# Completion tracking of the slot scatter moved from two parity semaphores to four serialised lanes

A Trainium2 kernel in raw Bass, reviewed for correctness before it was run.

## The reference

~~~python
import numpy as np
import jax
import jax.numpy as jnp
def _softmax(x, axis=-1):
    return jax.nn.softmax(x, axis=axis)
def _gelu(x):
    return jax.nn.gelu(x, approximate=True)
def _silu(x):
    return jax.nn.silu(x)
def _sigmoid(x):
    return jax.nn.sigmoid(x)
def _layernorm(x, axis=-1, eps=1e-05):
    m = jnp.mean(x, axis=axis, keepdims=True)
    v = jnp.var(x, axis=axis, keepdims=True)
    return (x - m) / jnp.sqrt(v + eps)
def _scatter_add(tgt, idx, src, axis=0):
    return tgt.at[idx].add(src)
def _segment_sum(src, seg, n):
    return jax.ops.segment_sum(src, seg, n)
kernel_name = 'mk_sandwich_d1_jaxref_r8_afa092'
def setup_inputs(seed: int=0):
    np.random.seed(seed)
    _w = jnp.asarray
    def _L0_attn_setup():
        import jax, jax.numpy as jnp
        import numpy as np
        B, S, E, H = (4, 512, 128, 16)
        D = E // H
        def _phi(x):
            return jax.nn.elu(x) + 1.0
        key = jax.random.key(seed)
        k1, k2, k3 = jax.random.split(key, 3)
        x = jax.random.normal(k1, (B, S, E), dtype=jnp.float32)
        W_qkv = jax.random.normal(k2, (E, 3 * E), dtype=jnp.float32) * E ** (-0.5)
        b_qkv = jnp.zeros((3 * E,), dtype=jnp.float32)
        W_proj = jax.random.normal(k3, (E, E), dtype=jnp.float32) * E ** (-0.5)
        b_proj = jnp.zeros((E,), dtype=jnp.float32)
        return {'x': x, 'W_qkv': W_qkv, 'b_qkv': b_qkv, 'W_proj': W_proj, 'b_proj': b_proj}
    _L0_attn_in = _L0_attn_setup()
    def _L0_ffn_setup():
        import jax, jax.numpy as jnp
        import numpy as np
        EPS = 1e-05
        LN_EPS = 1e-05
        NUM_EXPERTS = 8
        TOP_K = 2
        HIDDEN = 128
        INTER = 256
        def _swiglu(x, wg, wu, wd):
            return jax.nn.silu(x @ wg) * (x @ wu) @ wd
        key = jax.random.key(seed)
        ks = jax.random.split(key, 10)
        B, S, H, I, E = (8, 512, HIDDEN, INTER, NUM_EXPERTS)
        std_h = 1.0 / np.sqrt(H)
        std_i = 1.0 / np.sqrt(I)
        return {'x': jax.random.normal(ks[0], (B, S, H), dtype=jnp.float32), 'ln_scale': jnp.ones((H,), dtype=jnp.float32), 'ln_bias': jnp.zeros((H,), dtype=jnp.float32), 'gate_w': jax.random.normal(ks[1], (E, H), dtype=jnp.float32) * 0.01, 'Wg': jax.random.normal(ks[2], (E, H, I), dtype=jnp.float32) * std_h, 'Wu': jax.random.normal(ks[3], (E, H, I), dtype=jnp.float32) * std_h, 'Wd': jax.random.normal(ks[4], (E, I, H), dtype=jnp.float32) * std_i, 'sWg': jax.random.normal(ks[5], (H, I), dtype=jnp.float32) * std_h, 'sWu': jax.random.normal(ks[6], (H, I), dtype=jnp.float32) * std_h, 'sWd': jax.random.normal(ks[7], (I, H), dtype=jnp.float32) * std_i}
    _L0_ffn_in = _L0_ffn_setup()
    _d = {'L0_attn_x': _L0_attn_in['x'], 'L0_attn_W_qkv': _L0_attn_in['W_qkv'], 'L0_attn_b_qkv': _L0_attn_in['b_qkv'], 'L0_attn_W_proj': _L0_attn_in['W_proj'], 'L0_attn_b_proj': _L0_attn_in['b_proj'], 'L0_ffn_ln_scale': _L0_ffn_in['ln_scale'], 'L0_ffn_ln_bias': _L0_ffn_in['ln_bias'], 'L0_ffn_gate_w': _L0_ffn_in['gate_w'], 'L0_ffn_Wg': _L0_ffn_in['Wg'], 'L0_ffn_Wu': _L0_ffn_in['Wu'], 'L0_ffn_Wd': _L0_ffn_in['Wd'], 'L0_ffn_sWg': _L0_ffn_in['sWg'], 'L0_ffn_sWu': _L0_ffn_in['sWu'], 'L0_ffn_sWd': _L0_ffn_in['sWd']}
    _x0 = _d['L0_attn_x']
    _d['L0_attn_x'] = jax.random.normal(jax.random.fold_in(jax.random.key(seed), 1), (8, 1024, 128), dtype=_x0.dtype)
    del _x0
    return _d
def reference(L0_attn_x, L0_attn_W_qkv, L0_attn_b_qkv, L0_attn_W_proj, L0_attn_b_proj, L0_ffn_ln_scale, L0_ffn_ln_bias, L0_ffn_gate_w, L0_ffn_Wg, L0_ffn_Wu, L0_ffn_Wd, L0_ffn_sWg, L0_ffn_sWu, L0_ffn_sWd):
    def _L0_attn_ref(x, W_qkv, b_qkv, W_proj, b_proj):
        import jax, jax.numpy as jnp
        import numpy as np
        B, S, E, H = (4, 512, 128, 16)
        D = E // H
        def _phi(x):
            return jax.nn.elu(x) + 1.0
        b, s, _ = x.shape
        qkv = (x @ W_qkv + b_qkv).reshape(b, s, 3, H, D)
        q, k, v = (qkv[:, :, 0], qkv[:, :, 1], qkv[:, :, 2])
        pq, pk = (_phi(q), _phi(k))
        kv = jnp.einsum('bshd,bshm->bhmd', pk, v)
        z = 1.0 / (jnp.einsum('bshd,bhd->bsh', pq, pk.sum(axis=1)) + 1e-06)
        attn = jnp.einsum('bshd,bhmd,bsh->bshm', pq, kv, z)
        attn = attn.reshape(b, s, H * D)
        _proj = attn @ W_proj + b_proj
        return attn
    def _L0_ffn_ref(x, ln_scale, ln_bias, gate_w, Wg, Wu, Wd, sWg, sWu, sWd):
        import jax, jax.numpy as jnp
        import numpy as np
        EPS = 1e-05
        LN_EPS = 1e-05
        NUM_EXPERTS = 8
        TOP_K = 2
        HIDDEN = 128
        INTER = 256
        def _swiglu(x, wg, wu, wd):
            return jax.nn.silu(x @ wg) * (x @ wu) @ wd
        B, S, H = x.shape
        xf = x.reshape(-1, H)
        mu = jnp.mean(xf, axis=-1, keepdims=True)
        var = jnp.var(xf, axis=-1, keepdims=True)
        xn = (xf - mu) * jax.lax.rsqrt(var + LN_EPS) * ln_scale + ln_bias
        logits = xn @ gate_w.T
        probs = jax.nn.softmax(logits, axis=-1)
        tk_probs, tk_idx = jax.lax.top_k(probs, TOP_K)
        tk_probs = tk_probs / (jnp.sum(tk_probs, axis=-1, keepdims=True) + EPS)
        onehot = tk_idx[..., None] == jnp.arange(NUM_EXPERTS)[None, None, :]
        w = jnp.sum(tk_probs[..., None] * onehot.astype(tk_probs.dtype), axis=1)
        out = _swiglu(xf, sWg, sWu, sWd)
        for e in range(NUM_EXPERTS):
            out = out + w[:, e:e + 1] * _swiglu(xf, Wg[e], Wu[e], Wd[e])
        return out.reshape(B, S, H)
    x = L0_attn_x
    x = x + _layernorm(_L0_attn_ref(_layernorm(x, axis=-1), L0_attn_W_qkv, L0_attn_b_qkv, L0_attn_W_proj, L0_attn_b_proj), axis=-1)
    x = x + _layernorm(_L0_ffn_ref(_layernorm(x, axis=-1), L0_ffn_ln_scale, L0_ffn_ln_bias, L0_ffn_gate_w, L0_ffn_Wg, L0_ffn_Wu, L0_ffn_Wd, L0_ffn_sWg, L0_ffn_sWu, L0_ffn_sWd), axis=-1)
    return x
_drawn_inputs = setup_inputs
def setup_inputs(seed=0):
    import zlib
    import numpy as np
    out = dict(_drawn_inputs(seed))
    spreads = {'L0_attn_b_qkv': (0.0, 0.1),
     'L0_attn_b_proj': (0.0, 0.1),
     'L0_ffn_ln_scale': (1.0, 0.2),
     'L0_ffn_ln_bias': (0.0, 0.1)}
    factors = {}
    for name, (base, spread) in spreads.items():
        noise = np.random.default_rng([zlib.crc32(name.encode()), seed]).standard_normal(out[name].shape)
        drawn = base * np.exp(spread * noise) if base else spread * noise
        out[name] = jnp.asarray(drawn.astype(out[name].dtype))
    for name, factor in factors.items():
        out[name] = (out[name] * factor).astype(out[name].dtype)
    return out
~~~

## The kernel before

This version passed the check below.

Parts that the change does not touch are left out, as marked.

~~~python
import concourse.bass as bass
from concourse import mybir
from contextlib import ExitStack
P = 128
E = 128
B, S = 8, 1024
NT = S // P
HEADS, D = 16, 8
INTER = 256
IC = INTER // P
NE = 8
TOK = B * S
CAP = TOK + P
ROW = E + 4
UNITS = 2 * TOK // P + NE
SLOTS = NE * CAP + NE * P
PADS = 2 * (NE * P + NE * P)
C_AHEAD = 3
C_ADD_AT = (11, 12)
POOL_ADDS = 6
C_GROUPS = ((0, 2, 8), (2, 2, 8), (4, 2, 8), (6, 1, 5), (7, 1, 5))
QU = 8
GROUPS = UNITS // QU
HALF = QU // 2
LN_EPS = 1e-5
EPS = 1e-5
SHIFT = 17
XNORM_AT = (12, 13, 14, 15, 16, 17, 18, 19, 24, 25, 26, 27, 28, 29, 30, 31, 32, 33, 34, 35, 36, 37, 38, 39, 40, 41, 42, 43, 44, 45, 46, 47, 48)
PHI_AT = (21, 23, 27, 30, 33, 35, 39)
WEIGHTS_AT = (23, 25, 28, 29, 33, 34, 36)
ROUTER_AT = (36, 43, 44, 45, 46, 47, 49, 50, 51, 52, 53, 54, 55, 56, 57, 58, 59, 60, 61, 62, 63, 65, 66, 67, 68, 69, 70, 71, 72, 73, 74)
PRODUCTS_AT = (50, 59, 74, 81)
SLOTS_AT = (75, 76, 77, 80)
XN_DVE = 1
RANK_AT = 4
SETUP_AT = (17, 22, 23, 24, 25, 26, 27, 28, 29, 30, 31, 32)
FIRST_XNORM = 3
STAGES = 7
LATE = 2
LATE_EARLY = 3
LATE_EARLY_AT = (23, 33)
COUNT_AT = 5
TABLE_AT = 4
PACK_AT = 5
XNT_AT = 6
Q_AT = 6
XN_AT = 5
DVE_PAIR = 252
KEEP = 2 * NT * E + NT
def program(nc, x, w_qkv, b_qkv, w_proj, b_proj, ln_scale, ln_bias, gate_w, wg, wu, wd, swg, swu, swd, out):
    f32, f32r, bf16, i32 = mybir.dt.float32, mybir.dt.float32r, mybir.dt.bfloat16, mybir.dt.int32
    ALU, ACT, AX = mybir.AluOpType, mybir.ActivationFunctionType, mybir.AxisListType
    ds = bass.ds
    x_v = x.rearrange("b (p t) f -> b p (t f)", t=NT)
    out_v = out.rearrange("b (p t) f -> b p (t f)", t=NT)
    slots_dram = nc.dram_tensor("slots_dram", (SLOTS, ROW), f32, kind="Internal").ap()
    routed_dram = nc.dram_tensor("routed_dram", (2 * TOK + PADS, E), f32, kind="Internal").ap()
    routed_v = routed_dram[0:2 * TOK, :].rearrange("(b p t) f -> b p (t f)", b=B, p=P)
    ctx = ExitStack()
    with ctx:
        def sb(name, shape, dt=f32):
            return ctx.enter_context(nc.sbuf_tensor(name, shape, dt))
        def pb(name):
            return ctx.enter_context(nc.psum_tensor(name, [P, 512], f32))
        def sem(name):
            return ctx.enter_context(nc.semaphore(name))
# ... lines 67 to 96 left out
        gu_stage = keep[:, B - 2:B, 0:NE // 2 * 2 * INTER]
        u_row = [sb(f"u_row{i}", [P, NT, ROW]) for i in range(2)]
        slot_i = [sb(f"slot_i{i}", [P, 2 * NT], i32) for i in range(2)]
        spare_rows = u_row[1]
        xn = sb("xn", [P, NT, E])
        xnT = sb("xnT", [P, S])
# ... lines 103 to 152 left out
        hidT = sb("hidT", [P, 2, INTER])
        xb = u_row[0]
        yb = att
        xbT = [sb("xbT_hi", [P, 2, P], f32r), sb("xbT_lo", [P, 2, P], f32r)]
# ... lines 157 to 193 left out
        setup = sem("setup")
        setup_ps = sem("setup_ps")
        attn_ps, xnT_ps, q_ps, kv_ps, sum_ps = sem("attn_ps"), sem("xnT_ps"), sem("q_ps"), sem("kv_ps"), sem("sum_ps")
        uT_ps, logit_ps, rank_ps = sem("uT_ps"), sem("logit_ps"), sem("rank_ps")
        gu_ps, ht_ps, y_ps, xbT_ps = sem("gu_ps"), sem("ht_ps"), sem("y_ps"), sem("xbT_ps")
        cnt_ps = sem("cnt_ps")
        sgate_ps, sup_ps, sy_ps = sem("sgate_ps"), sem("sup_ps"), sem("sy_ps")
        xnT_sb, q_exp, kv_exp, uT_sb, r_done = sem("xnT_sb"), sem("q_exp"), sem("kv_exp"), sem("uT_sb"), sem("r_done")
        xbT_hi = sem("xbT_hi")
        ssilu, sy_sb = sem("ssilu"), sem("sy_sb")
        silu, ht_sb, y_sb = sem("silu"), sem("ht_sb"), sem("y_sb")
        y_normed = sem("y_normed")
        pool_added = sem("pool_added")
        u_norm, x_norm = sem("u_norm"), sem("x_norm")
        u_dve, u_act, xn_dve, xn_act = sem("u_dve"), sem("u_act"), sem("xn_dve"), sem("xn_act")
        logit_read, rank_read = sem("logit_read"), sem("rank_read")
        dve = sem("dve")
        sp_passed = sem("sp_passed")
        dve_passed, pool_passed = sem("dve_passed"), sem("pool_passed")
        att_sb, pq_sb, pk_sb, kvm_sb = sem("att_sb"), sem("pq_sb"), sem("pk_sb"), sem("kvm_sb")
        x1_done = sem("x1_done")
        r_ready, oh_ready, slots_ready, rc_ready = sem("r_ready"), sem("oh_ready"), sem("slots_ready"), sem("rc_ready")
        hid_sb, xbT_lo, yi_sb = sem("hid_sb"), sem("xbT_lo"), sem("yi_sb")
        w_split = sem("w_split")
        shid_sb = sem("shid_sb")
        pads_ready, table_ready = sem("pads_ready"), sem("table_ready")
        res_ready = sem("res_ready")
        scattered = [sem("scattered0"), sem("scattered1")]
        pads_in = sem("pads_in")
        xb_in = [sem("xb_in0"), sem("xb_in1")]
        y_out = [sem("y_out0"), sem("y_out1")]
        stored = sem("stored")
        y0_in, y1_in = [sem(f"y0_in{b}") for b in range(B)], [sem(f"y1_in{b}") for b in range(B)]
        def of(b, n, k=0):
            return b * n + k
        def is_int(b):
            return isinstance(b, int)
        def late(b):
            return is_int(b) and b >= B - LATE
        def uT_at(b):
            return xnT if is_int(b) and b == B - 1 else uT
        def kept(b, a, z):
            return keep[:, ds(b, 1), a:z].rearrange("p b n -> p (b n)")
        def schedule(eng, step):
            for s in range(3):
                step(s, s % 2)
            with eng.Fori(0, (B - 4) // 2) as j:
                step(j * 2 + 3, 1)
                step(j * 2 + 4, 0)
            for s in range(B - 1, B + 2):
                step(s, s % 2)
        def has(b):
            return not is_int(b) or 0 <= b < B
        block = ctx.enter_context(nc.Block())
        @block.sync
        def _(sp):
# ... lines 250 to 258 left out
            sp.dma_start(ln_sc[:, :], ln_scale.rearrange("(f a) -> f a", a=1)).then_inc(w_loaded, 16)
            sp.dma_start(ln_bi[:, :], ln_bias.rearrange("(f a) -> f a", a=1)).then_inc(w_loaded, 16)
            load_x(1)
            sp.dma_start(swgu[:, 0:INTER], swg).then_inc(sw_loaded, 16)
            sp.dma_start(swgu[:, INTER:2 * INTER], swu).then_inc(sw_loaded, 16)
            sp.dma_start(swdn[:, :].rearrange("p (c n) -> p c n", c=IC), swd.rearrange("(c p) n -> p c n", p=P)).then_inc(sw_loaded, 16)
            for h in range(2):
                e = slice(h * NE // 2, (h + 1) * NE // 2)
                stage = gu_stage[:, h, :].rearrange("p (e n) -> p e n", e=NE // 2)
                sp.dma_start(stage[:, :, 0:INTER], wg[e, :, :].rearrange("e p n -> p e n")).then_inc(ew_loaded, 16)
                sp.dma_start(stage[:, :, INTER:2 * INTER], wu[e, :, :].rearrange("e p n -> p e n")).then_inc(ew_loaded, 16)
            for e in range(NE):
                sp.dma_start(wdn[:, e, :].rearrange("p (c n) -> p c n", c=IC), wd[e, :, :].rearrange("(c p) n -> p c n", p=P)).then_inc(ew_loaded, 16)
            sp.wait_ge(consts, 1)
            sp.dma_start(slots_dram[NE * CAP:SLOTS, :].rearrange("(p e) n -> p (e n)", p=P),
                         spare_rows[:, :, :].rearrange("p e n -> p (e n)")).then_inc(spare_in, 16)
            for b in range(2, B):
                if b == B - 2:
                    sp.wait_ge(w_split, 4)
                load_x(b)
            sp.wait_ge(pads_ready, 1)
            for e in range(NE):
                row = sp.value_load(pad_i[0:1, e:e + 1], min_val=0, max_val=NE * CAP - P)
                sp.dma_start(slots_dram[ds(row, P), :], pad_rows[:, e, :]).then_inc(pads_in, 16)
            sp.wait_ge(table_ready, 1)
            sp.wait_ge(pads_in, 16 * NE)
            sp.wait_ge(spare_in, 16)
            for i in range(2):
                sp.wait_ge(scattered[i], 16 * 2 * NT * (B // 2))
            def load_unit(n, i):
                row = sp.value_load(unit_row[0:1, ds(n, 1)], min_val=0, max_val=SLOTS - P)
                sp.dma_start(xb[:, i, :], slots_dram[ds(row, P), :]).then_inc(xb_in[i // HALF], 16)
            for i in range(QU):
                load_unit(i, i)
            with sp.Fori(1, GROUPS) as j:
                for i in range(QU):
                    if i % HALF == 0:
                        sp.wait_ge(yi_sb, of(j, 2, i // HALF - 1))
                        sp.sem_inc(sp_passed, 1)
                    sp.wait_ge(xbT_ps, of(j, QU, i - QU + 1))
                    load_unit(j * QU + i, i)
            for b in range(B):
                if b < POOL_ADDS:
                    sp.wait_ge(pool_added, b + 1)
                else:
                    sp.wait_ge(res_ready, b - POOL_ADDS + 1)
                sp.dma_start(out_v[b, :, :], kept(b, 0, NT * E)).then_inc(stored, 16)
            sp.wait_ge(stored, 16 * B)
        @block.gpsimd
        def _(pool):
            g = nc.gpsimd
            n = [0]
            def link(ins):
                n[0] += 1
                ins.then_inc(setup, 1)
            link(g.memset(ident[:, :], 0.0))
# ... lines 315 to 326 left out
                link(g.memset(region[:, e:e + 1], float(e * CAP)))
            for i in range(QU):
                link(g.memset(powers[:, i:i + 1], float(NE ** i)))
            link(g.memset(unit_e[:, 0:2], 0.0))
            link(g.iota(tok2[:, :].rearrange("p (b t) -> p b t", b=B), [[2 * S, B], [2, NT]], base=0, channel_multiplier=2 * NT, allow_small_or_imprecise_dtypes=True))
            link(g.iota(unit_no[:, :], [[1, UNITS]], base=0, channel_multiplier=0, allow_small_or_imprecise_dtypes=True))
            pool.wait_ge(setup, n[0])
            link(g.affine_select(out=ident[:, :], in_=ident[:, :], compare_op=ALU.not_equal, fill=1.0, base=0, pattern=[[-1, P]], channel_multiplier=1))
            link(g.affine_select(out=tri[:, :], in_=tri[:, :], compare_op=ALU.is_gt, fill=0.0, base=0, pattern=[[1, P]], channel_multiplier=-1))
            link(g.affine_select(out=lower8[:, :, :], in_=lower8[:, :, :], compare_op=ALU.is_ge, fill=0.0, base=0, pattern=[[1, NE], [-1, NE]], channel_multiplier=0))
            link(g.affine_select(out=head_mask[:, :], in_=head_mask[:, :], compare_op=ALU.is_ge, fill=0.0, base=0, pattern=[[-D, HEADS]], channel_multiplier=1))
            link(g.iota(pad_rows[:, :, E:E + 1], [[2 * P, NE], [0, 1]], base=2 * TOK, channel_multiplier=2, allow_small_or_imprecise_dtypes=True))
            link(g.iota(spare_rows[:, :, E:E + 1], [[2, NE], [0, 1]], base=2 * TOK + 2 * NE * P, channel_multiplier=2 * NE, allow_small_or_imprecise_dtypes=True))
            pool.wait_ge(setup, n[0])
            g.affine_select(out=head_mask[:, :], in_=head_mask[:, :], compare_op=ALU.is_ge, fill=0.0, base=D - 1, pattern=[[D, HEADS]], channel_multiplier=-1).then_inc(consts, 1)
            pool.wait_ge(ew_loaded, 16 * (4 + NE))
            halves = [(gu_stage[:, h, :], [w[:, h * NE // 2:(h + 1) * NE // 2, :].rearrange("p e n -> p (e n)") for w in wgu]) for h in range(2)]
            for stage, (hi, _) in halves:
                g.tensor_copy(hi, stage).then_inc(w_split, 1)
            pool.wait_ge(w_split, 2)
            for stage, (hi, lo) in halves:
                g.tensor_tensor(lo, stage, hi.bitcast(f32), ALU.subtract).then_inc(w_split, 1)
            def scatter(k, par):
                pool.wait_ge(slots_ready, of(k, 1, 1))
                pool.sem_inc(pool_passed, 1)
                for t in range(NT):
                    for c in range(2):
                        g.indirect_dma_start(slots_dram, bass.IndirectOffsetOnAxis(ap=slot_i[par][:, c * NT + t:c * NT + t + 1], axis=0),
                                             u_row[par][:, t, :], None).then_inc(scattered[par], 16)
            with pool.Fori(0, B // 2) as j:
                scatter(j * 2, 0)
                scatter(j * 2 + 1, 1)
            def scatter_y(n_, i, half):
                pool.wait_ge(y_sb, n_ + 1)
                pool.wait_ge(yi_sb, half)
                pool.sem_inc(pool_passed, 1)
                g.indirect_dma_start(routed_dram, bass.IndirectOffsetOnAxis(ap=yi[:, i:i + 1], axis=0), yb[:, i, :], None).then_inc(y_out[i // HALF], 16)
            with pool.Fori(0, GROUPS) as j:
                for i in range(QU):
                    scatter_y(j * QU + i, i, j * 2 + (i // HALF + 1))
            for i in range(2):
                pool.wait_ge(y_out[i], 16 * HALF * (GROUPS))
            def add_rows(b, c, in_):
                pool.dma_start(kept(b, NT * E, 2 * NT * E).rearrange("p (t n) -> p t n", n=E), routed_v[b, :, :].rearrange("p (t c n) -> p t c n", c=2, n=E)[:, :, c, :],
                               accum_op=ALU.add).then_inc(in_[b], 16)
            for b in range(C_AHEAD):
                add_rows(b, 0, y0_in)
            for b in range(B):
                pool.wait_ge(y0_in[b], 16)
                add_rows(b, 1, y1_in)
                if b + C_AHEAD < B:
                    add_rows(b + C_AHEAD, 0, y0_in)
            for b in range(POOL_ADDS):
                pool.wait_ge(y_normed, b + 1)
                g.tensor_tensor(kept(b, 0, NT * E), kept(b, 0, NT * E), kept(b, NT * E, 2 * NT * E), ALU.add).then_inc(pool_added, 1)
        @block.tensor
        def _(pe):
# ... lines 384 to 417 left out
            def queries(f):
                for i in range(2):
                    pe.wait_ge(xnT_sb, of(f, 2, i + 1))
                    if not is_int(f) or f > 0:
                        pe.wait_ge(att_sb, of(f, 4, i - 1))
                    mm(bank_p[i][:, :], bias_bf[:, 0:E], ones_bf[:, :], start=True, stop=False)
# ... lines 424 to 441 left out
            def shared(m, par, stage):
                half = 1 if stage in (3, 5, 6) else 0
                H = m * 2 + half
                k = par * 2 + half
                first = is_int(m) and m == 0 and half == 0
                def gate_up(c, which):
                    bank = ring[(k + 2 * c + which) % 4]
# ... lines 449 to 459 left out
                if stage in (2, 5):
                    gate_up(1, 0)
                    if not first:
                        pe.wait_ge(sy_sb, of(m, 2, half))
                    gate_up(1, 1)
# ... lines 465 to 470 left out
            def transpose_u(k, par, uses):
                for i in uses:
                    pe.wait_ge(u_act if i else u_dve, of(k, 1, 1))
                    if i == 1 and has(k + 1):
                        pe.wait_ge(kvm_sb, of(k, 1, 2))
                    for t in range(4 * i, 4 * i + 4):
                        last = nc.tensor.transpose(bank_t[1 - i][:, (t % 4) * P:(t % 4 + 1) * P], u_row[par][:, t, 0:E], ident[:, :])
                    last.then_inc(uT_ps, 1)
            def logits(k):
# ... lines 480 to 492 left out
            def step(s, par):
                m = s - 1
                if has(s):
                    keys_values(s)
                if is_int(s) and s == B:
                    late_stages(0, LATE_EARLY)
                if has(m):
                    transpose_u(m, 1 - par, range(1))
                if has(s):
                    attn(s, range(2))
                own = has(m) and not late(m)
                for stage in range(STAGES):
                    if own:
                        shared(m, 1 - par, stage)
                    if stage < 2 and has(s):
                        attn(s, range(stage + 2, stage + 3))
                    if stage == 1 and has(m):
                        transpose_u(m, 1 - par, range(1, 2))
                        logits(m)
                    if has(m) and stage == RANK_AT:
                        ranks(m)
                    if has(s + 1) and stage == XNT_AT:
                        transpose_xn(s + 1)
                    if has(s + 1) and stage == Q_AT:
                        queries(s + 1)
            def late_stages(a, z):
# ... lines 519 to 555 left out
            def group(j, first, final):
                e = group_experts()
                for i in range(QU):
                    n_ = j * QU + i
                    if not (final and i == QU - 1):
                        transpose_x(j, i + 1)
                    pe.wait_ge(xbT_lo, n_ + 1)
                    for a, b_ in ((1, 0), (0, 0), (0, 1)):
                        last = mm(bank_g[i % 2][:, :], xbT[a][:, i % 2, :], wgu[b_][:, ds(e[i], 1), :].rearrange("p e n -> p (e n)"), start=a == 1, stop=b_ == 1)
                    last.then_inc(gu_ps, 1)
                    if i == PACK_AT and not final:
                        load_pack(j + 1)
                    if not first or i >= 2:
                        down(n_ - 2, i % 2, e[i - 2])
                    if not first or i >= 1:
                        hid_t(n_ - 1, (i + 1) % 2)
                return e
            load_pack(0)
            transpose_x(0, 0)
            NJ = GROUPS
            group(0, True, False)
            with pe.Fori(1, NJ - 1) as j:
                group(j, False, False)
            e = group(NJ - 1, False, True)
# ... lines 580 to 583 left out
        def _(act):
            A = nc.scalar.activation
# ... lines 586 to 604 left out
            def u_of(k, par):
                act.wait_ge(u_norm, of(k, 1, 1))
                for t in range(NT // 2, NT):
                    ins = A(u_row[par][:, t, 0:E], kept(k, t * E, (t + 1) * E), ACT.Identity, bias=nb_u[:, t:t + 1], scale=r_u[:, t:t + 1])
                ins.then_inc(u_act, 1)
            def xn_of(f, par):
# ... lines 611 to 620 left out
            def step(s, par):
                if has(s - 2) and not late(s - 2):
                    router_exp(s - 2)
                if has(s):
                    exps(s)
                k = s - 1
                if is_int(s) and s == B:
                    late_stages(0, LATE_EARLY)
                if has(k):
                    u_of(k, 1 - par)
                    uT_of(k, 0)
                if is_int(k) and k == B - 1:
                    uT_of(k, 1)
                    router_exp(k)
                    late_stages(LATE_EARLY, LATE * STAGES)
                    return
                own = has(k) and not late(k)
                for stage in range(STAGES):
                    if own:
                        shared(k, 1 - par, stage)
                    if has(k) and stage == 1:
                        uT_of(k, 1)
                        if late(k):
                            router_exp(k)
                    if has(s + 1) and stage == XN_AT:
                        xn_of(s + 1, 1 - par)
                    if has(s + 1) and stage == XNT_AT:
                        xnT_of(s + 1)
            def shared(m, par, stage):
                half = 1 if stage in (3, 5, 6) else 0
                k = par * 2 + half
                if stage in (0, 2, 3, 5):
                    c = 1 if stage in (2, 5) else 0
                    act.wait_ge(sgate_ps, of(m, 4, 2 * half + c + 1))
                    if not (is_int(m) and m == 0 and half == 0):
                        act.wait_ge(shid_sb, of(m, 4, 2 * half + c - 1))
                    A(act_s[:, c, :], ring[(k + 2 * c) % 4][:, :], ACT.Silu).then_inc(ssilu, 1)
# ... lines 658 to 670 left out
            def y_of(n_, i, j, first):
                act.wait_ge(y_ps, n_ + 1)
                if not first:
                    act.wait_ge(y_out[i // HALF], (j - (1 if i >= QU - 2 else 0)) * 16 * HALF)
                A(yb[:, i, :], bank_h[i % 2][:, INTER:INTER + E], ACT.Copy, scale=yw[:, i:i + 1]).then_inc(y_sb, 1)
            def unit(j, i, first, y_first):
                n_ = j * QU + i
                x_hi(n_ + 1, (i + 1) % 2)
                silu_of(n_, i % 2)
                if not first or i >= 2:
                    y_of(n_ - 2, (i - 2) % QU, j, y_first)
                if not first or i >= 1:
                    ht_of(n_ - 1, (i - 1) % 2)
            x_hi(0, 0)
            for i in range(QU):
                unit(0, i, True, True)
            for i in range(QU):
                unit(1, i, False, i < 2)
            with act.Fori(2, GROUPS - 1) as j:
                for i in range(QU):
                    unit(j, i, False, False)
            J = GROUPS - 1
# ... lines 693 to 709 left out
        def _(dv):
            v = nc.vector
            base, n = [0], [0]
            def inc(ins):
                n[0] += 1
                ins.then_inc(dve, 1)
                return n[0]
            def wait(k=None):
                dv.wait_ge(dve, base[0] + (n[0] if k is None else k))
            def link(ins):
                inc(ins)
# ... lines 721 to 735 left out
            def stats(src, st, mv, ve, tiles=NT):
# ... lines 737 to 739 left out
                wait(k)
                dv.sem_inc(dve_passed, 1)
                for t in range(tiles):
                    k = inc(v.bn_aggr(mv[:, t, :], st[:, t, :]))
                    yield
                wait(k)
                k = inc(v.tensor_scalar(ve, mv[:, 0:tiles, 1], LN_EPS, None, ALU.add))
                yield
                wait(k)
# ... lines 749 to 752 left out
            def weights_setup():
                dv.wait_ge(consts, 1)
                dv.wait_ge(w_loaded, 16 * 7)
                inc(v.tensor_scalar(gate_s[:, :], gate_t[:, :], ln_sc[:, 0:1], None, ALU.mult))
                v.tensor_scalar(ln_bi_w[:, :], ones[:, :], ln_bi[:, 0:1], None, ALU.mult).then_inc(setup_ps, 1)
                c = inc(v.tensor_scalar(bias3[0:3, 0:2 * E], bias3[0:3, 0:2 * E], 1.0, None, ALU.add))
                yield
                for i in range(3):
# ... lines 761 to 775 left out
            def phi(f):
# ... lines 777 to 788 left out
                v.tensor_tensor(kvm[:, 0:E].rearrange("p (h m) -> p h m", m=D), bank_t[0][:, 0:E].rearrange("p (h m) -> p h m", m=D),
                                head_mask[:, :].unsqueeze(2).to_broadcast([P, HEADS, D]), ALU.mult)
                v.tensor_scalar(kvm[:, E:E + HEADS], head_mask[:, :], bank_t[0][:, E:E + 1], None, ALU.mult).then_inc(kvm_sb, 1)
                yield
            def hidden(n_, i):
                dv.wait_ge(silu, n_ + 1)
                v.tensor_tensor(hid[:, i, :], act_g[:, i, :], bank_g[i][:, INTER:2 * INTER], ALU.mult).then_inc(hid_sb, 1)
            def products(m, par):
                for half in range(2):
                    for c in range(2):
                        count = of(m, 4, 2 * half + c + 1)
                        dv.wait_ge(ssilu, count)
                        dv.wait_ge(sup_ps, count)
                        if not (is_int(m) and m == 0):
                            dv.wait_ge(sy_ps, of(m, 2, half - 1))
                        v.tensor_tensor(hid_s[:, half, c, :], act_s[:, c, :], ring[(par * 2 + half + 2 * c + 1) % 4][:, :], ALU.mult).then_inc(shid_sb, 1)
                        yield
            def attention(f):
                for i in range(4):
                    dv.wait_ge(attn_ps, of(f, 4, i + 1))
                    a = bank_p[i % 2][:, :].rearrange("p (h n) -> p h n", h=2)
                    c = inc(v.tensor_scalar(zt[:, i % 2, :, :], a[:, :, E:E + HEADS], 1e-6, None, ALU.add))
                    yield
                    wait(c)
                    c = inc(v.reciprocal(zr[:, i % 2, :, :], zt[:, i % 2, :, :]))
                    yield
                    wait(c)
                    for h in range(2):
                        last = v.tensor_tensor(att[:, 2 * i + h, :].rearrange("p (h m) -> p h m", m=D), a[:, h, 0:E].rearrange("p (h m) -> p h m", m=D),
                                               zr[:, i % 2, h, :].unsqueeze(2).to_broadcast([P, HEADS, D]), ALU.mult)
                    last.then_inc(att_sb, 1)
                    yield
                dv.wait_ge(att_sb, of(f, 4, 4))
            def residual(k, par):
                x1 = kept(k, 0, NT * E).rearrange("p (t n) -> p t n", n=E)
                for t in range(NT):
                    last = v.scalar_tensor_tensor(out=x1[:, t, :], in0=att[:, t, :], scalar=r_ax[:, t:t + 1], in1=kept(k, t * E, (t + 1) * E), op0=ALU.mult, op1=ALU.add)
                    if t < NT - 1:
                        yield
                last.then_inc(x1_done, 1)
                v.scalar_tensor_tensor(out=kept(k, 2 * NT * E, KEEP), in0=mv_a[:, :, 0], scalar=-1.0, in1=r_ax[:, 0:NT], op0=ALU.mult, op1=ALU.mult)
                yield
                dv.wait_ge(x1_done, of(k, 1, 1))
                dv.sem_inc(dve_passed, 1)
                yield from stats(lambda t: x1[:, t, :], st_a, mv_u, ve_u[:, :])
                yield from rsqrt(r_u[:, :], ve_u[:, :], nt_u[:, :])
                if is_int(k) and k == 1:
                    dv.wait_ge(spare_in, 16)
                    dv.wait_ge(w_split, 4)
                if not is_int(k) or k >= 2:
                    dv.wait_ge(scattered[par], (k - par) * (8 * 2 * NT))
                v.scalar_tensor_tensor(out=nb_u[:, :], in0=mv_u[:, :, 0], scalar=-1.0, in1=r_u[:, :], op0=ALU.mult, op1=ALU.mult).then_inc(u_norm, 1)
                yield
                for t in range(NT // 2):
                    last = v.tensor_scalar(u_row[par][:, t, 0:E], x1[:, t, :], mv_u[:, t, 0:1], r_u[:, t:t + 1], ALU.subtract, ALU.mult)
                    if t < NT // 2 - 1:
                        yield
                last.then_inc(u_dve, 1)
                yield
            def att_norm(f):
                yield from stats(lambda t: att[:, t, :], st_a, mv_a, ve[:, 0:NT])
                yield from rsqrt(r_ax[:, 0:NT], ve[:, 0:NT], nt_[:, 0:NT])
            def x_norm_of(g, par):
                r = r_ax[:, NT:2 * NT]
                dv.wait_ge(x_loaded[par], (g - par) * 8 + 16)
                dv.sem_inc(dve_passed, 1)
                yield from stats(lambda t: kept(g, t * E, (t + 1) * E), st_1, mv_1, ve[:, NT:2 * NT])
                yield from rsqrt(r, ve[:, NT:2 * NT], nt_[:, NT:2 * NT])
                if not is_int(g) or g > 0:
                    dv.wait_ge(xnT_ps, of(g, 2))
                v.scalar_tensor_tensor(out=nb_x[:, :], in0=mv_1[:, :, 0], scalar=-1.0, in1=r, op0=ALU.mult, op1=ALU.mult).then_inc(x_norm, 1)
                yield
                for t in range(XN_DVE):
                    last = v.tensor_scalar(xn[:, t, :], kept(g, t * E, (t + 1) * E), mv_1[:, t, 0:1], r_ax[:, NT + t:NT + t + 1], ALU.subtract, ALU.mult)
                    if t < XN_DVE - 1:
                        yield
                last.then_inc(xn_dve, 1)
                yield
# ... lines 867 to 871 left out
            def router(m, par):
# ... lines 873 to 877 left out
                wait(c)
                c = inc(v.tensor_scalar(ve_4[:, :], ve_4[:, :], LN_EPS, None, ALU.add))
                yield
                wait(c)
# ... lines 882 to 926 left out
                yield
                v.tensor_scalar(u_row[par][:, :, E + 1], i1[:, :], -1.0, float(NE), ALU.mult, ALU.add)
                v.tensor_copy(u_row[par][:, :, E], tok2[:, ds(m * NT, NT)])
                yield
                dv.wait_ge(oh_ready, of(m, 1, 1))
                total_at[0] = inc(v.tensor_reduce(total_new[:, :], oh_bf[:, :, :].rearrange("p t e -> p e t"), AX.X, ALU.add))
                yield
            def weights(m, par):
# ... lines 935 to 940 left out
                wait(c)
                c = inc(v.tensor_scalar(den[:, :], den[:, :], 1.0, None, ALU.add))
                yield
                wait(c)
                c = inc(v.reciprocal(wden[:, :], den[:, :]))
                yield
                wait(c)
                v.tensor_copy(u_row[par][:, :, E + 2], wden[:, :])
                yield
                v.scalar_tensor_tensor(out=u_row[par][:, :, E + 3], in0=r_exp[:, :, NE], scalar=-1.0, in1=wden[:, :], op0=ALU.add, op1=ALU.mult).then_inc(slots_ready, 1)
                yield
            def slots(m, par):
# ... lines 953 to 977 left out
            def table():
# ... lines 979 to 982 left out
                inc(v.tensor_tensor(pad_f[:, :], cnt[:, :], region[:, :], ALU.add))
                c = inc(v.tensor_scalar(tl_i[:, :], cnt[:, :], float(P - 1), None, ALU.add))
                yield
                wait(c)
                c = inc(v.tensor_scalar(tl_s[:, :], tl_i[:, :], 7, None, ALU.arith_shift_right))
                yield
                wait(c)
# ... lines 990 to 1012 left out
                wait(c)
                inc(v.tensor_scalar(unit_row[:, :], pk_i[:, :], (1 << SHIFT) - 1, None, ALU.bitwise_and))
                c = inc(v.tensor_scalar(unit_w[:, :], pk_i[:, :], SHIFT, None, ALU.arith_shift_right))
                yield
                wait(c)
                inc(v.tensor_copy(unit_ef[:, :], unit_w[:, :]))
                c = inc(v.tensor_scalar(unit_e[:, 2:2 + UNITS], unit_w[:, :], float(NE - 1), None, ALU.min))
                yield
                wait(c)
# ... lines 1022 to 1029 left out
                inc(v.tensor_copy(own_i[:, :], own_f[:, :]))
                c = inc(v.tensor_scalar(before_i[:, :], before_i[:, :], 3 * QU, None, ALU.logical_shift_left))
                yield
                wait(c)
                v.tensor_tensor(unit_pack[:, :], own_i[:, :], before_i[:, :], ALU.bitwise_or).then_inc(table_ready, 1)
                wait()
            def final_step(m, par):
# ... lines 1037 to 1051 left out
                for i, _ in enumerate(shared, len(LATE_EARLY_AT)):
                    if i >= 2:
                        for _ in range(TABLE_AT):
                            next(units, None)
                for _ in units:
                    pass
            def step(s, par):
                if is_int(s) and s == B:
                    final_step(s - 1, 1 - par)
                    return
                side = [(phi(s) if has(s) else nothing(), PHI_AT),
                        (x_norm_of(s + 1, 1 - par) if has(s + 1) else nothing(), XNORM_AT),
                        (weights(s - 2, par) if has(s - 2) and not late(s - 2) else nothing(), WEIGHTS_AT),
                        (router(s - 1, 1 - par) if has(s - 1) else nothing(), ROUTER_AT),
                        (products(s - 1, 1 - par) if has(s - 1) and not late(s - 1) else nothing(), PRODUCTS_AT),
                        (slots(s - 1, 1 - par) if has(s - 1) else nothing(), SLOTS_AT)]
                if is_int(s) and s == 0:
                    for _ in side[0][0]:
                        for _ in range(FIRST_XNORM):
                            next(side[1][0], None)
                for i, _ in enumerate(main(s, par)):
                    for strand, at in side:
                        if i in at:
                            next(strand, None)
                if has(s - 1) and late(s - 1):
                    side.append((weights(s - 1, 1 - par), ()))
                for strand, _ in side:
# ... lines 1079 to 1081 left out
            for i, _ in enumerate(x_norm_of(0, 0)):
                if i in SETUP_AT:
                    next(setup_strand, None)
            for _ in setup_strand:
                pass
# ... lines 1087 to 1089 left out
            LOOPS = (B - 4) // 2
            with dv.Fori(0, LOOPS) as j:
                base[0], n[0] = j * DVE_PAIR + start, 0
                step(j * 2 + 3, 1)
# ... lines 1094 to 1101 left out
            def tails(j, h, first):
                u = slice(h * HALF, (h + 1) * HALF)
                dv.wait_ge(xb_in[h], j * 16 * HALF + 16 * HALF)
                if not first:
                    dv.wait_ge(y_out[h], j * 16 * HALF)
                c = inc(v.tensor_tensor(other[:, u], xb[:, u, E + 1], unit_ef[:, ds(j * QU + h * HALF, HALF)], ALU.not_equal))
# ... lines 1108 to 1115 left out
                wait(c)
                dv.sem_inc(yi_sb, 1)
                yield
            def units(j, first, final):
                for i in range(QU):
                    n_ = j * QU + i
                    if i % HALF == 0:
                        t = tails(j, i // HALF, first)
                    next(t, None)
                    if not (final and i == QU - 1):
                        x_lo(n_ + 1, (i + 1) % 2)
                    next(t, None)
                    hidden(n_, i % 2)
                    if i % HALF == 0:
# ... lines 1130 to 1134 left out
            start = base[0] + n[0]
            with dv.Fori(1, GROUPS - 1) as j:
                base[0], n[0] = (j - 1) * (2 * 4) + start, 0
                units(j, False, False)
# ... lines 1139 to 1165 left out
            def c_add(g, k):
                first, batches, _ = C_GROUPS[g]
                for b in range(first, first + batches):
# ... lines 1169 to 1171 left out
                    yield
            normed = None
            for g in range(len(C_GROUPS)):
                for _ in c_stats(g):
# ... lines 1176 to 1188 left out
_INS = ['L0_attn_x', 'L0_attn_W_qkv', 'L0_attn_b_qkv', 'L0_attn_W_proj', 'L0_attn_b_proj', 'L0_ffn_ln_scale',
        'L0_ffn_ln_bias', 'L0_ffn_gate_w', 'L0_ffn_Wg', 'L0_ffn_Wu', 'L0_ffn_Wd', 'L0_ffn_sWg', 'L0_ffn_sWu', 'L0_ffn_sWd']
def kernel(**inputs):
# ... lines 1192 to 1197 left out
    for name in _INS:
        a = _np.ascontiguousarray(inputs[name])
        arrays[f"in_{name}"] = a
        args.append(nc.dram_tensor(f"in_{name}", a.shape, _mybir.dt.from_np(a.dtype), kind="ExternalInput").ap())
    args.append(nc.dram_tensor("out_dram", (B, S, E), _mybir.dt.float32, kind="ExternalOutput").ap())
# ... lines 1203 to 1206 left out
~~~

## The change

The scatter of normalised rows into `slots_dram` issues 16 indirect DMAs per batch on the Pool queue. Instead of leaving a whole batch in flight on one semaphore per parity, the change deals the DMAs over `LANES = 4` semaphores and lets Pool reissue on a lane only after that lane's previous DMA has landed. At most four scatters are then outstanding. The consumers (VectorE before it rewrites `u_row`, SP before it loads the first unit) wait on every lane, and batches 0 and 1 are peeled from the Pool loop so the first four issues need no wait.

~~~diff
--- before.py
+++ after.py
@@ -24,8 +24,9 @@
 HALF = QU // 2
 LN_EPS = 1e-5
 EPS = 1e-5
 SHIFT = 17
+LANES = 4
 XNORM_AT = (12, 13, 14, 15, 16, 17, 18, 19, 24, 25, 26, 27, 28, 29, 30, 31, 32, 33, 34, 35, 36, 37, 38, 39, 40, 41, 42, 43, 44, 45, 46, 47, 48)
 PHI_AT = (21, 23, 27, 30, 33, 35, 39)
 WEIGHTS_AT = (23, 25, 28, 29, 33, 34, 36)
 ROUTER_AT = (36, 43, 44, 45, 46, 47, 49, 50, 51, 52, 53, 54, 55, 56, 57, 58, 59, 60, 61, 62, 63, 65, 66, 67, 68, 69, 70, 71, 72, 73, 74)
@@ -217,9 +218,9 @@
         w_split = sem("w_split")
         shid_sb = sem("shid_sb")
         pads_ready, table_ready = sem("pads_ready"), sem("table_ready")
         res_ready = sem("res_ready")
-        scattered = [sem("scattered0"), sem("scattered1")]
+        lane_out = [sem(f"lane_out{i}") for i in range(LANES)]
         pads_in = sem("pads_in")
         xb_in = [sem("xb_in0"), sem("xb_in1")]
         y_out = [sem("y_out0"), sem("y_out1")]
         stored = sem("stored")
@@ -282,10 +283,10 @@
                 sp.dma_start(slots_dram[ds(row, P), :], pad_rows[:, e, :]).then_inc(pads_in, 16)
             sp.wait_ge(table_ready, 1)
             sp.wait_ge(pads_in, 16 * NE)
             sp.wait_ge(spare_in, 16)
-            for i in range(2):
-                sp.wait_ge(scattered[i], 16 * 2 * NT * (B // 2))
+            for lane in lane_out:
+                sp.wait_ge(lane, 16 * (2 * NT // LANES) * B)
             def load_unit(n, i):
                 row = sp.value_load(unit_row[0:1, ds(n, 1)], min_val=0, max_val=SLOTS - P)
                 sp.dma_start(xb[:, i, :], slots_dram[ds(row, P), :]).then_inc(xb_in[i // HALF], 16)
             for i in range(QU):
@@ -350,11 +351,17 @@
                 pool.wait_ge(slots_ready, of(k, 1, 1))
                 pool.sem_inc(pool_passed, 1)
                 for t in range(NT):
                     for c in range(2):
+                        i = 2 * t + c
+                        if not (is_int(k) and k == 0 and i < LANES):
+                            pool.wait_ge(lane_out[i % LANES], k * 16 * (2 * NT // LANES) + 16 * (i // LANES))
+                            pool.sem_inc(pool_passed, 1)
                         g.indirect_dma_start(slots_dram, bass.IndirectOffsetOnAxis(ap=slot_i[par][:, c * NT + t:c * NT + t + 1], axis=0),
-                                             u_row[par][:, t, :], None).then_inc(scattered[par], 16)
-            with pool.Fori(0, B // 2) as j:
+                                             u_row[par][:, t, :], None).then_inc(lane_out[i % LANES], 16)
+            scatter(0, 0)
+            scatter(1, 1)
+            with pool.Fori(1, B // 2) as j:
                 scatter(j * 2, 0)
                 scatter(j * 2 + 1, 1)
             def scatter_y(n_, i, half):
                 pool.wait_ge(y_sb, n_ + 1)
@@ -835,9 +842,11 @@
                 if is_int(k) and k == 1:
                     dv.wait_ge(spare_in, 16)
                     dv.wait_ge(w_split, 4)
                 if not is_int(k) or k >= 2:
-                    dv.wait_ge(scattered[par], (k - par) * (8 * 2 * NT))
+                    for lane in lane_out:
+                        dv.wait_ge(lane, (k - 1) * (16 * 2 * NT // LANES))
+                    dv.sem_inc(dve_passed, 1)
                 v.scalar_tensor_tensor(out=nb_u[:, :], in0=mv_u[:, :, 0], scalar=-1.0, in1=r_u[:, :], op0=ALU.mult, op1=ALU.mult).then_inc(u_norm, 1)
                 yield
                 for t in range(NT // 2):
                     last = v.tensor_scalar(u_row[par][:, t, 0:E], x1[:, t, :], mv_u[:, t, 0:1], r_u[:, t:t + 1], ALU.subtract, ALU.mult)
~~~

## The check

The check is the build for the chip, then a run in the instruction-level simulator with its race detector on. The run must end, and the outputs must be finite and agree with the reference within bounds. The ways it can end:

A. it passes
B. a data race: two accesses to the same memory (SBUF, PSUM or DRAM) that nothing orders, a PSUM bank conflict among them
C. a semaphore race: a wait that different increments can meet, or an increment or clear that is not ordered with a wait and can change what the wait sees
D. deadlock or hang: instructions wait on each other for ever, whether the build finds the cycle, the simulator stops, or the run times out
E. NaN or inf turns up in an output or on the way
F. wrong values: finite, but they differ from the reference by more than the check allows
G. a read of memory that was never written or still holds another tile's data, or an access out of bounds
H. the build refuses the kernel: no space, an operand or instruction that the hardware rules do not allow, or a check of the builder such as low-precision accumulation
I. the chip stops the program with an error

## The review, before the run

**Lane counts on Pool.** Each batch issues `i = 2*t + c` = 0..15, so each lane gets `2*NT//LANES` = 4 DMAs of +16, or 64 per batch. Before DMA `i` of batch `k`, the lane has received `k*4 + i//4` DMAs. The wait is `k * 16 * (2 * NT // LANES) + 16 * (i // LANES)` = 64k + 16·(i//4), which is exactly all of them. For k=0, i=4 it is 16; for k=1, i=0 it is 64; for k=7, i=15 it is 448+48 = 496. The only skipped waits are k=0, i<4, where the lane is empty. The peel makes `k == 0` a Python test, and `Fori(1, B // 2)` covers batches 2 to 7, so none is lost or repeated.

**Ambiguous increments.** The DMA page of the Trainium skill warns that two DMAs in flight on one semaphore can jointly fill a count that neither has earned alone. Here a lane never has two in flight, so its increments form a chain. Each threshold is a multiple of 16 that one known completion reaches.

**VectorE reuse of `u_row[par]`.** `residual(k)` must see batch k-2 fully read. Batches 0..k-2 put (k-1)·64 on each lane, and the wait is `(k - 1) * (16 * 2 * NT // LANES)` = (k-1)·64. For k=2 that is 64, for k=7 it is 384. All four lanes are waited on, and each lane's last DMA follows its earlier ones, so all 16 reads are covered. The waits precede the `nb_u` instruction that raises `u_norm`, so ScalarE's half of the row writes in `u_of` is ordered too.

**Run-ahead, the least trusted place.** The parity semaphores could not advance past a waiter, because batch k scatters only after `residual(k)`. A lane can: batch k-1 may already be adding to it while VectorE waits for batch k-2. The wait is a greater-or-equal on a totally ordered chain, so extra increments only confirm it. Pool already runs ahead of SP in the same way on `pool_added`, so the pattern is not new to this kernel.

**`slot_i[par]`.** It is rewritten by `slots(m)` in step m+1, after `residual(m)` has waited for batch m-2. Columns E to E+3 of `u_row` are likewise written after that wait.

**SP hand-over.** Each lane's final count is 8·64 = 512, and the wait is `16 * (2 * NT // LANES) * B` = 512. `xb` aliases `u_row[0]`, so this also protects the first unit loads.

**Deadlock.** Pool's lane waits depend only on DMAs already issued. `residual(k)` needs `slots_ready` for batch k-2. That comes from `weights(s - 2)`, so for batch k-2 in step k, while `main` reaches the lane wait of `residual(k)` only in step k+1. `residual(7)` needs batches 0..5, and `weights(5)` runs in step 7 because 5 is not late. The late batches 6 and 7 are not needed by any `residual`.

**Loop bookkeeping.** `dv.sem_inc(dve_passed, 1)` does not go through `inc`, so `DVE_PAIR = 252` stays right. No yield was added, so the strand positions hold. `pool_passed` and `dve_passed` have no visible waiter.

**Builder limits.** The net gain is two semaphores. Values reach 512, below the 1088 that `y_out` already reaches. SP already stacked five waits in a row, and VectorE now stacks four. Register-valued waits of this form already appear in other loops.

**Data.** Scatter destinations, shapes and dtypes are unchanged, and fewer writes overlap in DRAM. Nothing numeric moves. All three visible uses of `scattered` were replaced; a leftover in an omitted line would be a name error, which is unlikely.

Chances: A 90%, B 2%, C 4%, D 2%, E 0.3%, F 0.4%, G 0.3%, H 0.8%, I 0.2%.

Forecast: A.

## The result

The version passed the check. It also gave the right result on a Trainium2 chip.

## An earlier try

An earlier version of this change failed with a semaphore race:

~~~text
SemaphoreRace: Pool (I-611) waits for semaphore $167 scattered0 >= 16, which can be met by Pool (I-598) (incremented it to 16) and also by Pool (I-604) (incremented it to 48): on hardware the wait may pass after either.
~~~

From that version to this one:

~~~diff
--- before.py
+++ after.py
@@ -19,19 +19,19 @@
 C_ADD_AT = (11, 12)
 POOL_ADDS = 6
 C_GROUPS = ((0, 2, 8), (2, 2, 8), (4, 2, 8), (6, 1, 5), (7, 1, 5))
 QU = 8
 GROUPS = UNITS // QU
 HALF = QU // 2
 LN_EPS = 1e-5
 EPS = 1e-5
 SHIFT = 17
-IN_FLIGHT = 3
+LANES = 4
 XNORM_AT = (12, 13, 14, 15, 16, 17, 18, 19, 24, 25, 26, 27, 28, 29, 30, 31, 32, 33, 34, 35, 36, 37, 38, 39, 40, 41, 42, 43, 44, 45, 46, 47, 48)
 PHI_AT = (21, 23, 27, 30, 33, 35, 39)
 WEIGHTS_AT = (23, 25, 28, 29, 33, 34, 36)
 ROUTER_AT = (36, 43, 44, 45, 46, 47, 49, 50, 51, 52, 53, 54, 55, 56, 57, 58, 59, 60, 61, 62, 63, 65, 66, 67, 68, 69, 70, 71, 72, 73, 74)
 PRODUCTS_AT = (50, 59, 74, 81)
 SLOTS_AT = (75, 76, 77, 80)
 XN_DVE = 1
 RANK_AT = 4
 SETUP_AT = (17, 22, 23, 24, 25, 26, 27, 28, 29, 30, 31, 32)
@@ -213,19 +213,19 @@
         dve_passed, pool_passed = sem("dve_passed"), sem("pool_passed")
         att_sb, pq_sb, pk_sb, kvm_sb = sem("att_sb"), sem("pq_sb"), sem("pk_sb"), sem("kvm_sb")
         x1_done = sem("x1_done")
         r_ready, oh_ready, slots_ready, rc_ready = sem("r_ready"), sem("oh_ready"), sem("slots_ready"), sem("rc_ready")
         hid_sb, xbT_lo, yi_sb = sem("hid_sb"), sem("xbT_lo"), sem("yi_sb")
         w_split = sem("w_split")
         shid_sb = sem("shid_sb")
         pads_ready, table_ready = sem("pads_ready"), sem("table_ready")
         res_ready = sem("res_ready")
-        scattered = [sem("scattered0"), sem("scattered1")]
+        lane_out = [sem(f"lane_out{i}") for i in range(LANES)]
         pads_in = sem("pads_in")
         xb_in = [sem("xb_in0"), sem("xb_in1")]
         y_out = [sem("y_out0"), sem("y_out1")]
         stored = sem("stored")
         y0_in, y1_in = [sem(f"y0_in{b}") for b in range(B)], [sem(f"y1_in{b}") for b in range(B)]
         def of(b, n, k=0):
             return b * n + k
         def is_int(b):
             return isinstance(b, int)
@@ -278,20 +278,20 @@
                     sp.wait_ge(w_split, 4)
                 load_x(b)
             sp.wait_ge(pads_ready, 1)
             for e in range(NE):
                 row = sp.value_load(pad_i[0:1, e:e + 1], min_val=0, max_val=NE * CAP - P)
                 sp.dma_start(slots_dram[ds(row, P), :], pad_rows[:, e, :]).then_inc(pads_in, 16)
             sp.wait_ge(table_ready, 1)
             sp.wait_ge(pads_in, 16 * NE)
             sp.wait_ge(spare_in, 16)
-            for i in range(2):
-                sp.wait_ge(scattered[i], 16 * 2 * NT * (B // 2))
+            for lane in lane_out:
+                sp.wait_ge(lane, 16 * (2 * NT // LANES) * B)
             def load_unit(n, i):
                 row = sp.value_load(unit_row[0:1, ds(n, 1)], min_val=0, max_val=SLOTS - P)
                 sp.dma_start(xb[:, i, :], slots_dram[ds(row, P), :]).then_inc(xb_in[i // HALF], 16)
             for i in range(QU):
                 load_unit(i, i)
             with sp.Fori(1, GROUPS) as j:
                 for i in range(QU):
                     if i % HALF == 0:
                         sp.wait_ge(yi_sb, of(j, 2, i // HALF - 1))
@@ -346,23 +346,27 @@
                 g.tensor_copy(hi, stage).then_inc(w_split, 1)
             pool.wait_ge(w_split, 2)
             for stage, (hi, lo) in halves:
                 g.tensor_tensor(lo, stage, hi.bitcast(f32), ALU.subtract).then_inc(w_split, 1)
             def scatter(k, par):
                 pool.wait_ge(slots_ready, of(k, 1, 1))
                 pool.sem_inc(pool_passed, 1)
                 for t in range(NT):
                     for c in range(2):
-                        if 2 * t + c >= IN_FLIGHT:
-                            pool.wait_ge(scattered[par], (k - par) * (8 * 2 * NT) + 16 * (2 * t + c - IN_FLIGHT + 1))
+                        i = 2 * t + c
+                        if not (is_int(k) and k == 0 and i < LANES):
+                            pool.wait_ge(lane_out[i % LANES], k * 16 * (2 * NT // LANES) + 16 * (i // LANES))
+                            pool.sem_inc(pool_passed, 1)
                         g.indirect_dma_start(slots_dram, bass.IndirectOffsetOnAxis(ap=slot_i[par][:, c * NT + t:c * NT + t + 1], axis=0),
-                                             u_row[par][:, t, :], None).then_inc(scattered[par], 16)
-            with pool.Fori(0, B // 2) as j:
+                                             u_row[par][:, t, :], None).then_inc(lane_out[i % LANES], 16)
+            scatter(0, 0)
+            scatter(1, 1)
+            with pool.Fori(1, B // 2) as j:
                 scatter(j * 2, 0)
                 scatter(j * 2 + 1, 1)
             def scatter_y(n_, i, half):
                 pool.wait_ge(y_sb, n_ + 1)
                 pool.wait_ge(yi_sb, half)
                 pool.sem_inc(pool_passed, 1)
                 g.indirect_dma_start(routed_dram, bass.IndirectOffsetOnAxis(ap=yi[:, i:i + 1], axis=0), yb[:, i, :], None).then_inc(y_out[i // HALF], 16)
             with pool.Fori(0, GROUPS) as j:
                 for i in range(QU):
@@ -833,19 +837,21 @@
                 yield
                 dv.wait_ge(x1_done, of(k, 1, 1))
                 dv.sem_inc(dve_passed, 1)
                 yield from stats(lambda t: x1[:, t, :], st_a, mv_u, ve_u[:, :])
                 yield from rsqrt(r_u[:, :], ve_u[:, :], nt_u[:, :])
                 if is_int(k) and k == 1:
                     dv.wait_ge(spare_in, 16)
                     dv.wait_ge(w_split, 4)
                 if not is_int(k) or k >= 2:
-                    dv.wait_ge(scattered[par], (k - par) * (8 * 2 * NT))
+                    for lane in lane_out:
+                        dv.wait_ge(lane, (k - 1) * (16 * 2 * NT // LANES))
+                    dv.sem_inc(dve_passed, 1)
                 v.scalar_tensor_tensor(out=nb_u[:, :], in0=mv_u[:, :, 0], scalar=-1.0, in1=r_u[:, :], op0=ALU.mult, op1=ALU.mult).then_inc(u_norm, 1)
                 yield
                 for t in range(NT // 2):
                     last = v.tensor_scalar(u_row[par][:, t, 0:E], x1[:, t, :], mv_u[:, t, 0:1], r_u[:, t:t + 1], ALU.subtract, ALU.mult)
                     if t < NT // 2 - 1:
                         yield
                 last.then_inc(u_dve, 1)
                 yield
             def att_norm(f):
~~~

## Why

**The earlier try decides what mattered.** It kept one semaphore per parity and let three scatters be outstanding on it. Its wait was `pool.wait_ge(scattered[par], (k - par) * (8 * 2 * NT) + 16 * (2 * t + c - IN_FLIGHT + 1))`.

For k = 0 and 2*t + c = 3 this gives 16. No other even k gives 16, so the reported wait belongs to the first trip of that loop. Three scatters had already been issued on `scattered0`, worth 16, 32 and 48. The wait meant "the first has landed", but any of the three could bring the count to 16. The tool names two of them, those that brought it to 16 and to 48: the wait "can be met by Pool (I-598) (incremented it to 16) and also by Pool (I-604) (incremented it to 48)".

**Pool's lane waits.** In the passing version scatter i of batch k waits for `k * 16 * (2 * NT // LANES) + 16 * (i // LANES)` = 64k + 16·(i // 4). That is the sum of everything issued so far on lane `i % LANES`. At k = 1, i = 0 it is 64; at k = 7, i = 15 it is 496. A full-sum wait by the engine that issues the DMAs has one meaning, and each lane holds at most one unfinished DMA. The four issues without a wait (k = 0, i < 4) each go to an empty lane.

A threshold 16 lower would leave two scatters on one lane and bring back the reported race. A `LANES` that does not divide 16 would also break the formula: with 3, lane 0 gets six scatters per batch while `2 * NT // LANES` counts five. Neither was run.

**VectorE before it rewrites `u_row[par]`.** `residual(k)` waits on every lane for `(k - 1) * (16 * 2 * NT // LANES)` = 64(k - 1), which is batches 0 to k - 2. For k = 2 that is 64 on each of four lanes, or 16 scatters. The wait stands before the instruction that raises `u_norm`. It therefore guards both VectorE's half of the rows and ScalarE's half in `u_of`. Waiting on lane 0 only would leave some reads of the buffer uncovered, even counting the lane waits that Pool passed before that lane's last issue: scatters 13 to 15 (not run). Should a later batch already be adding to a lane, its scatter was issued only after Pool saw the previous one land, so the threshold still has one meaning.

**Liveness.** Before the change the wait was for all batches of the same parity up to k - 2. The new wait adds only older batches of the other parity, which Pool issues earlier in its own order. Pool's new waits look only at scatters already issued. No new wait makes Pool depend on later VectorE work, and the run ended.

**SP and `xb`.** Each lane ends at 8 · 64 = 512, and SP waits for `16 * (2 * NT // LANES) * B` = 512 on all four. This matters because `xb = u_row[0]`: the first unit loads overwrite rows that the scatters read. It also orders the reads of `slots_dram` after the scatters.

**Trip cover.** `scatter(0, 0)` and `scatter(1, 1)` with `pool.Fori(1, B // 2)` give batches 0 to 7 once each.

**Not settled.** Lanes, the peeled batches, the added `sem_inc` lines and the VectorE waits all changed together between the failing and the passing version. The message speaks for the lanes. Nothing shows whether the peel or the increments of `pool_passed` and `dve_passed` are needed, nor what the limit of four does to the time.

## On a chip

The run on a Trainium2 chip gave the right result, but one run does not try every completion order. The DMA page of the Trainium skill says that a DMA's 16 increments come from engines that finish independently, so two DMAs on one semaphore can jointly fill a count. The code excludes this by keeping one DMA per lane in flight, which does not depend on the order seen in the run.

## The review in hindsight

The forecast was right. The deciding step was "Here a lane never has two in flight, so its increments form a chain", backed by checking that every Pool threshold equals all increments issued so far on that lane. That is the difference from the earlier try, whose wait for 16 stood behind three outstanding scatters.

Under run-ahead the review says "batch k-1 may already be adding to it while VectorE waits for batch k-2". `slots_ready` for batch k - 1 is raised before the wait, and run-ahead can occur there. The body that places `residual` is left out, so this cannot be fully checked, and the conclusion holds either way.

## What to carry to other kernels

When a change limits how many DMAs are in flight, compare each wait's threshold with the sum of all increments issued on that semaphore before it. If the threshold is the whole sum, check also that nothing more can be issued on that semaphore until the wait passes, or that each further DMA is issued only after the one before it has landed. If it is a partial count and the DMAs it counts are still outstanding together with others, different ones can meet it, which is what the race detector refused in the earlier try. One way to keep n in flight is n semaphores with at most one unfinished DMA on each; then check that a consumer that needs the whole set waits on all of them.
